# A change to a kernel

A Trainium2 kernel in raw Bass. Each change is traced through the code before it is run; then its result is given, and at the end why.

## The inputs

From the reference program:

~~~python
kernel_name = 'mk_seq_preln_d1_jaxref_r8_7a6895'
_drawn_inputs = setup_inputs
def setup_inputs(seed: int=0):
    np.random.seed(seed)
    _w = jnp.asarray
    def _L0_attn_setup():
        import jax, jax.numpy as jnp
        import numpy as np
        HEAD_SIZE = 64
        key = jax.random.key(seed)
        ks = jax.random.split(key, 5)
        B, N, D, H, E, O = (2, 256, 128, 16, HEAD_SIZE, 128)
        return {'query': jax.random.normal(ks[0], (B, N, D), dtype=jnp.float32), 'Wq': jax.random.normal(ks[1], (H, D, E), dtype=jnp.float32) / np.sqrt(D), 'Wk': jax.random.normal(ks[2], (H, D, E), dtype=jnp.float32) / np.sqrt(D), 'Wv': jax.random.normal(ks[3], (H, D, E), dtype=jnp.float32) / np.sqrt(D), 'Wp': jax.random.normal(ks[4], (H * E, O), dtype=jnp.float32) / np.sqrt(H * E), 'bp': jnp.zeros((O,), dtype=jnp.float32)}
    _L0_attn_in = _L0_attn_setup()
    def _L0_ffn_setup():
        import jax, jax.numpy as jnp
        import numpy as np
        EPS = 1e-06
        N_EXPERTS = 8
        def _rms_norm(x, scale, eps=EPS):
            mean_sq = jnp.mean(x.astype(jnp.float32) ** 2, axis=-1, keepdims=True)
            s = scale.astype(jnp.float32) * jax.lax.rsqrt(mean_sq + eps)
            return x * s.astype(x.dtype)
        def _dist2(x, y):
            nx = jnp.sum(x ** 2, axis=-1)[..., :, None]
            ny = jnp.sum(y ** 2, axis=-1)[..., None, :]
            return nx + ny - 2.0 * (x @ y.T)
        key = jax.random.key(seed)
        ks = jax.random.split(key, 5)
        dim, hidden, E = (128, 256, N_EXPERTS)
        x = jax.random.normal(ks[0], (4, 256, dim), dtype=jnp.float32)
        scale = jnp.ones((dim,), dtype=jnp.float32)
        centroids = jax.random.normal(ks[1], (E, dim), dtype=jnp.float32)
        up_w = jax.random.normal(ks[2], (E, dim, hidden * 2), dtype=jnp.float32) * dim ** (-0.5)
        down_w = jax.random.normal(ks[3], (E, hidden, dim), dtype=jnp.float32) * hidden ** (-0.5)
        return {'x': x, 'scale': scale, 'centroids': centroids, 'up_w': up_w, 'down_w': down_w}
    _L0_ffn_in = _L0_ffn_setup()
    _d = {'L0_attn_query': _L0_attn_in['query'], 'L0_attn_Wq': _L0_attn_in['Wq'], 'L0_attn_Wk': _L0_attn_in['Wk'], 'L0_attn_Wv': _L0_attn_in['Wv'], 'L0_attn_Wp': _L0_attn_in['Wp'], 'L0_attn_bp': _L0_attn_in['bp'], 'L0_ffn_scale': _L0_ffn_in['scale'], 'L0_ffn_centroids': _L0_ffn_in['centroids'], 'L0_ffn_up_w': _L0_ffn_in['up_w'], 'L0_ffn_down_w': _L0_ffn_in['down_w']}
    _x0 = _d['L0_attn_query']
    _d['L0_attn_query'] = jax.random.normal(jax.random.fold_in(jax.random.key(seed), 1), (8, 512, 128), dtype=_x0.dtype)
    del _x0
    return _d
def setup_inputs(seed=0):
    import zlib
    import numpy as np
    out = dict(_drawn_inputs(seed))
    spreads = {'L0_attn_bp': (0.0, 0.1), 'L0_ffn_scale': (1.0, 0.2)}
    factors = {}
    for name, (base, spread) in spreads.items():
        noise = np.random.default_rng([zlib.crc32(name.encode()), seed]).standard_normal(out[name].shape)
        drawn = base * np.exp(spread * noise) if base else spread * noise
        out[name] = jnp.asarray(drawn.astype(out[name].dtype))
    for name, factor in factors.items():
        out[name] = (out[name] * factor).astype(out[name].dtype)
    return out
~~~

## The kernel

This version passes the check below. Parts that the changes do not touch are left out, as marked.

~~~python
from contextlib import ExitStack
import concourse.bass as bass
from concourse import mybir
F32 = mybir.dt.float32
F32R = mybir.dt.float32r
BF16 = mybir.dt.bfloat16
ALU = mybir.AluOpType
ACT = mybir.ActivationFunctionType
AX = mybir.AxisListType
P = 128
class Shapes:
    def __init__(self, x, wq, up_w):
# ... lines 13 to 19 left out
SLOTS = 3
# ... lines 21 to 25 left out
def work_order():
    head = [("xT", 0, 0)] + [(w, p, 0) for p in (0, 1) for w in "qk"]
# ... lines 28 to 39 left out
    assert len(head) == PRE and len(body) == LOOP and LOOP % 2 == 0
    return head, body
def attention(nc, t, dram, sh):
    NB, PAIRS, TILES, N = sh.B, sh.PAIRS, sh.TILES, sh.N
    head_uses, body_uses = work_order()
    bank_of = {("head",) + u[:2]: (1 + i) % 2 for i, u in enumerate(head_uses)}
    bank_of |= {("body",) + u[:2]: (1 + PRE + i) % 2 for i, u in enumerate(body_uses)}
    def use(part, kind, index):
        uses = head_uses if part == "head" else body_uses
        return [u[:2] for u in uses].index((kind, index))
    with ExitStack() as ctx:
        def sb(name, shape, dt=F32):
            return ctx.enter_context(nc.sbuf_tensor(name, shape, dt))
        def pb(name):
            return ctx.enter_context(nc.psum_tensor(name, [P, 512], F32))
        def sem(name):
            return ctx.enter_context(nc.semaphore(name))
        x, ident = t["x"], t["ident"]
        w_raw = sb("w_raw", [P, 3, 1024])
        w_hi = {w: sb(f"W{w}_hi", [P, 1024], F32R) for w in "qkv"}
        w_lo = {w: sb(f"W{w}_lo", [P, 1024], F32R) for w in "qkv"}
        wp = sb("wp", [P, PAIRS, P])
        bp = sb("bp", [P, 1])
        ones = sb("ones", [P, 64])
        stats = sb("stats", [P, TILES, 6])
        pause = sb("pause", [P, 1])
        meanvar = sb("meanvar", [P, TILES, 2])
        varps = sb("varps", [P, TILES])
        rstd = sb("rstd", [P, TILES])
        power = sb("power", [P, TILES])
        xn = sb("xn", [P, TILES, P])
        xT_hi = sb("xT_hi", [P, N], F32R)
        xT_lo = sb("xT_lo", [P, N], F32R)
        V = sb("V", [P, TILES, 1024])
        T1q = sb("T1q", [P, SLOTS, 2, N], F32R)
        T1k = sb("T1k", [P, SLOTS, 2, N], F32R)
        T2q = sb("T2q", [P, SLOTS, 2, N], F32R)
        T2k = sb("T2k", [P, SLOTS, 2, N], F32R)
        negmax = sb("negmax", [P, SLOTS, 2, 4], F32R)
        probs = sb("probs", [P, 2, 2, TILES, N])
        half_sums = sb("half_sums", [P, 2, N])
        prob_sums = sb("prob_sums", [P, 2, 2, N])
        out_T = sb("out_T", [P, PAIRS, N])
        den_rows = sb("den_rows", [P, 2, N])
        den = sb("den", [P, 2, 8])
        rden = sb("rden", [P, 2, 8])
        rden_rows = sb("rden_rows", [P, 2, N])
        last_rden = sb("last_rden", [P, N])
        proj_T = sb("proj_T", [P, N])
        st = [pb("st0"), pb("st1")]
# ... lines 90 to 100 stand in the diff
        s_n1 = [sem(f"den_out{i}") for i in range(2)]
        s_n2 = [sem(f"rden_out{i}") for i in range(2)]
        s_n3 = [sem(f"rden_in{i}") for i in range(2)]
        CR = {"st_done": 24, "exp_done": 2, "av_done": 2, "o_done": 2, "sums_done": 4, "rden_done": 2,
              "proj_done": 1, "proj_copied": 1, "den_done": 2, "scaled": 2, "x1_done": 1, "den_copied": 1}
        def v_sum(name, n):
            return n + CR[name]
        def in_slot(p):
            return len(range(p % SLOTS, PAIRS, SLOTS)), p // SLOTS
        def dma_of_slot(b, p):
            a, k = in_slot(p)
            return 16 * a * b + 16 * (k + 1)
        def pair_before_in_slot(b, p):
            return 8 * b + (p - SLOTS if p >= SLOTS else {0: -2, 1: -1, 2: -3}[p])
        def of_parity(p):
            return len(range(p % 2, PAIRS - 1, 2))
        def wait_work_free(eng, part, kind, index, b):
            i = use(part, kind, index)
            if part == "head" and i < 2:
                return
            if i >= 2:
                prev = [(head_uses if part == "head" else body_uses)[i - 2]]
            else:
                eng.wait_ge(s["hi_done"], 32 * b + 8)
                eng.wait_ge(s["lo_done"], 32 * b + 8)
                eng.wait_ge(s["x1_done"], v_sum("x1_done", b))
                return
            for k, n, ahead in prev:
                bb = b + ahead
                if k in "qk":
                    g = 16 * bb + 2 * n + (k == "k")
                    eng.wait_ge(s["hi_done"], 2 * g + 2)
                    eng.wait_ge(s["lo_done"], 2 * g + 2)
                elif k == "xT":
                    eng.wait_ge(s["xT_lo_done"], bb + 1)
                elif k == "v":
                    eng.wait_ge(s["v_act" if n % 2 == 0 else "v_dve"], 4 * bb + n // 2 + 1)
                elif k == "den" and n == PAIRS - 1:
                    eng.wait_ge(s["last_rden"], bb + 1)
                elif k == "den":
# ... lines 141 to 154 stand in the diff
                if w == "q":
                    sp.dma_start(T2q[0:64, p % SLOTS].bitcast(F32), T1q[0:64, p % SLOTS].bitcast(F32)).then_inc(s_dup_q[p % SLOTS], 16)
                else:
                    sp.dma_start(T1k[64:P, p % SLOTS].bitcast(F32), T1k[0:64, p % SLOTS].bitcast(F32)).then_inc(s_dup_k[p % SLOTS], 16)
            def max_row(p, hh, bb):
                sp.wait_ge(s["max_done"], 64 * bb + 8 * p + 4 * hh + 4)
                sp.dma_start(T2q[64:65, p % SLOTS, hh, :].bitcast(F32).rearrange("o (p j) -> o p j", j=4),
                             negmax[:, p % SLOTS, hh, :].bitcast(F32)).then_inc(s_c[p % SLOTS][hh], 16)
            def sums_out(p, b):
                sp.wait_ge(s["den_copied"], v_sum("den_copied", 7 * b + p + 1))
                for hh in range(2):
                    sp.dma_start(den[64 * hh:64 * hh + 64, p % 2, :],
                                 den_rows[64 * hh:64 * hh + 1, p % 2, :].rearrange("o (q j) -> o q j", j=8)
                                 ).then_inc(s_n1[p % 2], 16)
            def rden_out(p, b):
                sp.wait_ge(s["rden_done"], v_sum("rden_done", 7 * b + p + 1))
                sp.dma_start(dram["rden"][p % 2].rearrange("(q j) -> q j", j=8), rden[:, p % 2, :]
                             ).then_inc(s_n2[p % 2], 16)
            def rden_in(p, b):
                sp.wait_ge(s_n2[p % 2], 16 * of_parity(p) * b + 16 * (p // 2) + 16)
                for hh in range(2):
                    row = dram["rden"][p % 2:p % 2 + 1, 512 * hh:512 * hh + 512]
                    sp.dma_start(rden_rows[64 * hh:64 * hh + 64, p % 2, :], row.to_broadcast([64, 512])
                                 ).then_inc(s_n3[p % 2], 16)
            for p in (0, 1):
                dup("q", p, 0)
# ... lines 181 to 183 left out
            with sp.Fori(0, NB) as b:
                for i in range(8):
                    if i >= 2:
                        rden_out(i - 2, b)
                    if i < 7:
                        max_row(i + 1, 0, b)
                    if i <= 5:
                        dup("q", i + 2, b)
                        dup("k", i + 2, b)
                    if i >= 2:
                        rden_in(i - 2, b)
                    if i < 7:
                        max_row(i + 1, 1, b)
                    if i >= 1:
                        sums_out(i - 1, b)
                dup("q", 0, b + 1)
                rden_out(6, b)
                dup("k", 0, b + 1)
                rden_in(6, b)
                dup("q", 1, b + 1)
                dup("k", 1, b + 1)
                max_row(0, 0, b + 1)
                max_row(0, 1, b + 1)
            for p in (0, 1):
                sp.wait_ge(s_dup_q[p], dma_of_slot(NB, p))
                sp.wait_ge(s_dup_k[p], dma_of_slot(NB, p))
            for hh in range(2):
                sp.wait_ge(s_c[0][hh], dma_of_slot(NB, 0))
# ... lines 212 to 218 stand in the diff
                return work[bank_of[(part, kind, index)]]
            def transpose_x(part, b, bb):
                wait_work_free(pe, part, "xT", 0, b)
                pe.wait_ge(s["ln_done"], TILES * bb + TILES)
                out = bank(part, "xT", 0)
                for tile in range(TILES):
                    mm = pe.transpose(out[:, tile * P:(tile + 1) * P], xn[:, tile, :], ident[:, :])
                mm.then_inc(s["xT_done"], 1)
            def project(part, w, p, b, bb):
                pe.wait_ge(s["xT_hi_done"], bb + 1)
                pe.wait_ge(s["xT_lo_done"], bb + 1)
                wait_work_free(pe, part, w, p, b)
                out, cols = bank(part, w, p), slice(p * P, (p + 1) * P)
                pe.matmul(out[:, :], w_hi[w][:, cols], xT_hi[:, :], start=True, stop=False)
                pe.matmul(out[:, :], w_hi[w][:, cols], xT_lo[:, :], start=False, stop=False)
                pe.matmul(out[:, :], w_lo[w][:, cols], xT_hi[:, :], start=False, stop=True).then_inc(s["qk_done"], 1)
            def values(v, b):
                wait_work_free(pe, "body", "v", v, b)
                out, rows, cols = bank("body", "v", v), slice(v // 2 * P, v // 2 * P + P), slice(v % 2 * 512, v % 2 * 512 + 512)
                pe.matmul(out[:, :], xT_hi[:, rows], w_hi["v"][:, cols], start=True, stop=False)
                pe.matmul(out[:, :], xT_hi[:, rows], w_lo["v"][:, cols], start=False, stop=False)
                pe.matmul(out[:, :], xT_lo[:, rows], w_hi["v"][:, cols], start=False, stop=True).then_inc(s["v_done"], 1)
            def max_scores(p, j, bb, first=False):
                slot, hh = p % SLOTS, j // 4
                if j == 0:
                    g = 16 * bb + 2 * p + 1
# ... lines 245 to 251 left out
            def scores(p, u, b):
# ... lines 253 to 259 left out
                pe.matmul(st[u % 2][:, :], T2k[:, slot, hh, cols], T2q[:, slot, hh, :],
# ... lines 261 to 272 left out
                                   probs[:, p % 2, hh, blk, :], start=(blk == 0), stop=(blk == TILES - 1))
                if blk == TILES - 1:
                    mm.then_inc(s["av_done"], 1)
            def denominators(p, b):
                pe.wait_ge(s["sums_done"], v_sum("sums_done", 16 * b + 2 * p + 2))
                wait_work_free(pe, "body", "den", p, b)
                for hh in range(2):
                    mm = pe.matmul(bank("body", "den", p)[64 * hh:64 * hh + 64, :], ones[:, :],
                                   prob_sums[:, p % 2, hh, :], start=True, stop=True)
                mm.then_inc(s["den_done"], 1)
            def out_project(p, b):
                if p == 0:
                    pe.wait_ge(s["o_done"], v_sum("o_done", 8 * b + 7))
                if p == PAIRS - 1:
                    pe.wait_ge(s["last_scaled"], b + 1)
                else:
                    pe.wait_ge(s["scaled"], v_sum("scaled", 7 * b + p + 1))
                mm = pe.matmul(ob[0][:, :], wp[:, p, :], out_T[:, p, :], start=(p == 0), stop=(p == PAIRS - 1))
                if p == PAIRS - 1:
                    mm.then_inc(s["proj_done"], 1)
            def transpose_out(b):
                pe.wait_ge(s["proj_copied"], v_sum("proj_copied", b + 1))
                wait_work_free(pe, "body", "x1T", 0, b)
                for tile in range(TILES):
                    mm = pe.transpose(bank("body", "x1T", 0)[:, tile * P:(tile + 1) * P],
                                      proj_T[:, tile * P:(tile + 1) * P], ident[:, :])
                mm.then_inc(s["x1T_done"], 1)
# ... lines 300 to 308 stand in the diff
                        scores(i, u, b)
                        if i < 7:
                            max_scores(i + 1, u, b)
                        if i <= 5 and u in PROJECT_AT:
                            project("body", PROJECT_AT[u], i + 2, b, b)
                        if i == 0:
                            for v in VALUES_AT.get(u, ()):
                                values(v, b)
                        if i >= 1 and u in ATTEND_AT:
                            attend(i - 1, ATTEND_AT[u], b)
                        if i >= 1 and u == SUMS_AT:
                            denominators(i - 1, b)
                        if i == 6 and u == 7:
                            transpose_x("body", b, b + 1)
                project("body", "q", 0, b, b + 1)
                attend(7, 0, b)
                project("body", "k", 0, b, b + 1)
                attend(7, 1, b)
                project("body", "q", 1, b, b + 1)
                attend(7, 2, b)
                attend(7, 3, b)
                denominators(7, b)
                project("body", "k", 1, b, b + 1)
                for j in range(6):
                    max_scores(0, j, b + 1)
                    out_project(j, b)
                out_project(6, b)
                out_project(7, b)
                max_scores(0, 6, b + 1)
                max_scores(0, 7, b + 1)
                transpose_out(b)
        @block.scalar
# ... lines 341 to 347 stand in the diff
                              ).then_inc(s["wp_in"], 16)
            act.dma_start(bp[:, :], dram["bp"].rearrange("(o a) -> o a", a=1)).then_inc(s["wp_in"], 16)
            act.sem_inc(s["exp_done"], CR["exp_done"])
# ... lines 351 to 360 stand in the diff
                if part == "body":
                    act.wait_ge(s["qk_done"], 16 * bb)
                act.wait_ge(s["xT_done"], bb + 1)
                nc.scalar.activation(xT_hi[:, :], bank(part, "xT", 0)[:, :], ACT.Copy).then_inc(s["xT_hi_done"], 1)
            def hi(part, w, p, bb):
                if part == "body":
                    prev = pair_before_in_slot(bb, p)
                    act.wait_ge(s["st_done"], v_sum("st_done", 8 * prev + 8))
                act.wait_ge(s["qk_done"], 16 * bb + 2 * p + (w == "k") + 1)
                dst = T1q if w == "q" else T1k
                for hh in range(2):
                    nc.scalar.activation(dst[0:64, p % SLOTS, hh, :],
                                         bank(part, w, p)[64 * hh:64 * hh + 64, :], ACT.Copy
                                         ).then_inc(s["hi_done"], 1)
            def value_copy(v, b):
                act.wait_ge(s["av_done"], v_sum("av_done", 8 * b))
                act.wait_ge(s["v_done"], 8 * b + v + 1)
                nc.scalar.activation(V[:, v // 2, v % 2 * 512:v % 2 * 512 + 512], bank("body", "v", v)[:, :],
                                     ACT.Copy).then_inc(s["v_act"], 1)
            def exponentials(p, u, b):
                hh, blk = u // 4, u % 4
                if u == 0:
                    act.wait_ge(s["av_done"], v_sum("av_done", 8 * b + p - 1))
                    act.wait_ge(s["sums_done"], v_sum("sums_done", 16 * b + 2 * p - 2))
                act.wait_ge(s["st_done"], v_sum("st_done", 64 * b + 8 * p + u + 1))
                nc.scalar.activation(probs[:, p % 2, hh, blk, :], st[u % 2][:, :], ACT.Exp,
                                     scale=0.125).then_inc(s["exp_done"], 1)
            def out_copy(p, b):
                if p == 0:
                    act.wait_ge(s["proj_done"], v_sum("proj_done", b))
                act.wait_ge(s["av_done"], v_sum("av_done", 8 * b + p + 1))
                nc.scalar.activation(out_T[:, p, :], ob[p % 2][:, :], ACT.Copy).then_inc(s["o_done"], 1)
            def den_copy(p, b):
                act.wait_ge(s["rden_done"], v_sum("rden_done", 7 * b + max(p - 1, 0)))
# ... lines 395 to 404 stand in the diff
                        exponentials(i, u, b)
                        if i <= 5 and u in PROJECT_AT:
                            hi("body", PROJECT_AT[u], i + 2, b)
                        if i == 0:
                            for v in VALUES_AT.get(u, ()):
                                if v % 2 == 0:
                                    value_copy(v, b)
                        if i >= 1 and u == 6:
                            out_copy(i - 1, b)
                            den_copy(i - 1, b)
                        if i == 7 and u == 1:
                            x_hi("body", b + 1)
                for w in "qk":
                    hi("body", w, 0, b + 1)
                hi("body", "q", 1, b + 1)
                out_copy(7, b)
                hi("body", "k", 1, b + 1)
                act.wait_ge(s["proj_done"], v_sum("proj_done", b + 1))
                nc.scalar.activation(proj_T[:, :], ob[0][:, :], ACT.Identity, bias=bp[:, 0:1]
                                     ).then_inc(s["proj_copied"], 1)
        @block.vector
        def _(dve):
# ... lines 427 to 433 stand in the diff
            def bank(part, kind, index):
                return work[bank_of[(part, kind, index)]]
            def layer_norm(part, bb, at):
                steps = 3 * bb
                xt = x[:, bass.ds(at, TILES), :]
                for tile in range(TILES):
                    last = nc.vector.bn_stats(stats[:, tile, :], x[:, bass.ds(at + tile, 1), :])
                last.then_inc(s["ln_step"], 1)
                dve.wait_ge(s["ln_step"], steps + 1)
                nc.vector.memset(pause[:, :], 0.0)
                for tile in range(TILES):
                    last = nc.vector.bn_aggr(meanvar[:, tile, :], stats[:, tile, :])
                last.then_inc(s["ln_step"], 1)
                dve.wait_ge(s["ln_step"], steps + 2)
                nc.vector.tensor_scalar(varps[:, :], meanvar[:, :, 1], 1e-5, None, ALU.add).then_inc(s["ln_step"], 1)
            def normalise(part, bb, at):
                dve.wait_ge(s["rstd_ready"], bb + 1)
                if part == "body":
                    dve.wait_ge(s["xT_done"], bb)
                for tile in range(TILES):
                    nc.vector.tensor_scalar(xn[:, tile, :], x[:, bass.ds(at + tile, 1), :], meanvar[:, tile, 0:1],
                                            rstd[:, tile:tile + 1], ALU.subtract, ALU.mult
                                            ).then_inc(s["ln_done"], 1)
            def x_lo(part, bb):
                dve.wait_ge(s["xT_hi_done"], bb + 1)
                nc.vector.tensor_tensor(xT_lo[:, :], bank(part, "xT", 0)[:, :], xT_hi[:, :].bitcast(F32),
                                        ALU.subtract).then_inc(s["xT_lo_done"], 1)
            def lo(part, w, p, bb):
                g = 16 * bb + 2 * p + (w == "k")
                for hh in range(2):
                    dve.wait_ge(s["hi_done"], 2 * g + hh + 1)
                    out = T1q[64:P, p % SLOTS, hh, :] if w == "q" else T2k[0:64, p % SLOTS, hh, :]
                    up = (T1q if w == "q" else T1k)[0:64, p % SLOTS, hh, :]
                    nc.vector.tensor_tensor(out, bank(part, w, p)[64 * hh:64 * hh + 64, :], up.bitcast(F32),
                                            ALU.subtract).then_inc(s["lo_done"], 1)
            def negated_max(p, j, bb):
                dve.wait_ge(s["mx_done"], 64 * bb + 8 * p + j + 1)
                nc.vector.tensor_reduce(negmax[:, p % SLOTS, j // 4, j % 4:j % 4 + 1], mx[j % 2][:, :], AX.X, ALU.max,
                                        negate=True).then_inc(s["max_done"], 1)
            def value_copy(v, b):
                dve.wait_ge(s["av_done"], v_sum("av_done", 8 * b))
                dve.wait_ge(s["v_done"], 8 * b + v + 1)
                nc.vector.tensor_copy(V[:, v // 2, v % 2 * 512:v % 2 * 512 + 512], bank("body", "v", v)[:, :]
                                      ).then_inc(s["v_dve"], 1)
            def reciprocals(p, b):
                dve.wait_ge(s_n1[p % 2], 32 * of_parity(p) * b + 32 * (p // 2) + 32)
                dve.wait_ge(s["scaled"], v_sum("scaled", 7 * b + max(p - 1, 0)))
                nc.vector.reciprocal(rden[:, p % 2, :], den[:, p % 2, :]).then_inc(s["rden_done"], 1)
            def last_reciprocals(b):
                dve.wait_ge(s["den_done"], v_sum("den_done", 8 * b + 8))
                nc.vector.reciprocal(last_rden[:, :], bank("body", "den", 7)[:, :]).then_inc(s["last_rden"], 1)
            def last_scale(b):
                dve.wait_ge(s["o_done"], v_sum("o_done", 8 * b + 8))
# ... lines 487 to 504 stand in the diff
                nxt = TILES * ((b + 1) % NB)
                for i in range(8):
                    order = {u: [("m", u)] for u in range(8)}
                    for u, w in PROJECT_AT.items():
                        order[u] += [("lo", w)]
                    order[1] += [("r", 0)]
                    for u in range(8):
                        for what, n in order.get(u, []):
                            if what == "m" and i < 7:
                                negated_max(i + 1, n, b)
                            if what == "lo" and i <= 5:
                                lo("body", n, i + 2, b)
                            if what == "r" and i >= 2:
                                reciprocals(i - 2, b)
                        if i == 0:
                            for v in VALUES_AT.get(u, ()):
                                if v % 2 == 1:
                                    value_copy(v, b)
                    if i == 3:
                        layer_norm("body", b + 1, nxt)
                    if i == 5:
                        normalise("body", b + 1, nxt)
                    if i == 7:
                        x_lo("body", b + 1)
                for p in (0, 1):
                    for w in "qk":
                        lo("body", w, p, b + 1)
                    if p == 0:
                        reciprocals(6, b)
                for j in range(8):
                    negated_max(0, j, b + 1)
                    if j == 3:
                        last_reciprocals(b)
                        last_scale(b)
                dve.wait_ge(s["x1T_done"], b + 1)
                xb = x[:, bass.ds(TILES * b, TILES), :].rearrange("p t d -> p (t d)")
                nc.vector.tensor_tensor(xb, xb, bank("body", "x1T", 0)[:, :], ALU.add).then_inc(s["x1_done"], 1)
        @block.gpsimd
        def _(pool):
# ... lines 544 to 553 stand in the diff
            def sums(p, hh, b):
                pool.wait_ge(s["exp_done"], v_sum("exp_done", 64 * b + 8 * p + 4 * hh + 4))
                pool.wait_ge(s["sums_done"], v_sum("sums_done", 16 * b + 2 * p + hh))
                pr = probs[:, p % 2, hh]
                nc.gpsimd.tensor_tensor(half_sums[:, :, :], pr[:, 0:2, :], pr[:, 2:4, :], ALU.add
                                        ).then_inc(s["sums_step"], 1)
                pool.wait_ge(s["sums_step"], 16 * b + 2 * p + hh + 1)
                if hh == 0:
                    pool.wait_ge(s["den_done"], v_sum("den_done", 8 * b + p - 1))
                nc.gpsimd.tensor_tensor(prob_sums[:, p % 2, hh, :], half_sums[:, 0, :], half_sums[:, 1, :], ALU.add
                                        ).then_inc(s["sums_done"], 1)
            def scale(p, b):
                pool.wait_ge(s["o_done"], v_sum("o_done", 8 * b + p + 1))
# ... lines 567 to 572 stand in the diff
                for i in range(8):
                    sums(i, 0, b)
                    if i >= 2:
                        scale(i - 2, b)
                    if i == 4:
                        inverse_std(b + 1)
                    sums(i, 1, b)
                scale(6, b)
RUN = 4
class Blocks:
    def __init__(self, sh):
        self.TOKEN_TILES = sh.B * sh.TILES
        self.COUNT = -(-(self.TOKEN_TILES + sh.NE - 1) // RUN) * RUN
        self.REGION_BLOCKS = self.TOKEN_TILES + 1
        self.EMPTY = self.COUNT - self.TOKEN_TILES
        self.ROWS = (sh.NE * self.REGION_BLOCKS + self.EMPTY) * P
        self.WIDTH = 2 * sh.D + 1
def feed_forward(nc, t, dram, sh):
    NB, NE, TILES, N, D = sh.B, sh.NE, sh.TILES, sh.N, sh.D
    CH = sh.F // P
    bl = Blocks(sh)
    RUNS = bl.COUNT // RUN
    I32 = mybir.dt.int32
    with ExitStack() as ctx:
        def sb(name, shape, dt=F32):
            return ctx.enter_context(nc.sbuf_tensor(name, shape, dt))
        def pb(name):
            return ctx.enter_context(nc.psum_tensor(name, [P, 512], F32))
        def sem(name):
            return ctx.enter_context(nc.semaphore(name))
        x, ident = t["x"], t["ident"]
# ... lines 604 to 618 left out
        earlier = sb("earlier", [P, P], BF16)
# ... lines 620 to 650 left out
        rows = sb("rows", [P, 2, TILES, bl.WIDTH])
# ... lines 652 to 679 left out
        names = """small_in up_in down_in up_hi_done down_hi_done weights_split earlier_step power_ready cenT_done cen_split cen_step iota_done const_done rows_x held meansq_ready stats_step route_step place_step
            fill_done empty_out pool_setup ones_done next_done step rstd_ready xn_ready base_ready square_ready
            rrms_ready xr_ready xr_sq_ready xT_done xT_hi_done xT_lo_done dots_done chosen_ready place_done row_ready
            tables_step tables_ready fill_out
            xbT_done xbT_hi_done xbT_lo_done up_done gate_done act_done actT_done act_hi_done act_lo_done down_done
            result_ready""".split()
        s = {n: sem("f_" + n) for n in names}
        s_sent = [sem(f"f_sent{i}") for i in range(2)]
        s_xb = [sem(f"f_xb{i}") for i in range(RUN)]
        s_rest = [sem(f"f_rest{i}") for i in range(RUN)]
        s_out = [sem(f"f_out{i}") for i in range(RUN)]
# ... lines 691 to 693 left out
        out_rows = dram["out"].rearrange("b n d -> (b n) d")
        sorted_rows = dram["sorted"]
        @block.sync
        def _(sp):
            sp.dma_start(cen[:, :], dram["centroids"]).then_inc(s["small_in"], 16)
            sp.dma_start(cen_row[:, :, :], dram["centroids"].rearrange("(o e) d -> o e d", o=1).to_broadcast([P, NE, P])
                         ).then_inc(s["small_in"], 16)
            sp.dma_start(scale_row[:, :], dram["scale"].rearrange("(o d) -> o d", o=1).to_broadcast([P, P])
                         ).then_inc(s["small_in"], 16)
            sp.dma_start(up_raw[:, :].rearrange("d (e f) -> d e f", e=NE), dram["up_w"].rearrange("e d f -> d e f")
                         ).then_inc(s["up_in"], 16)
            sp.dma_start(down_raw[:, :].rearrange("f (c d) -> f c d", d=D),
                         dram["down_w"].rearrange("e (c f) d -> f (e c) d", c=CH)).then_inc(s["down_in"], 16)
# ... lines 707 to 718 left out
            for i in range(2):
                sp.wait_ge(s_sent[i], 16 * TILES * NB // 2)
# ... lines 721 to 753 left out
        def _(pe):
# ... lines 755 to 757 left out
            pe.transpose(turn[1][:, 0:NE], cen[:, :], ident[0:NE, 0:NE]).then_inc(s["cenT_done"], 1)
            def transpose_x(bb):
                pe.wait_ge(s["xr_ready"], TILES * bb + TILES + CR["xr_ready"])
                if not isinstance(bb, int):
                    pe.wait_ge(s["xT_lo_done"], bb)
                for tile in range(TILES):
                    mm = pe.transpose(turn[0][:, tile * P:(tile + 1) * P], xr[:, tile, :], ident[:, :])
                mm.then_inc(s["xT_done"], 1)
            def centroid_products(bb):
                pe.wait_ge(s["xT_lo_done"], bb + 1)
# ... lines 768 to 791 left out
            with pe.Fori(0, NB) as b:
# ... lines 793 to 797 left out
            def transpose_block(r, u):
# ... lines 799 to 802 left out
                pe.transpose(turn[u % 2][:, 0:P], xb[:, u, :], ident[:, :]).then_inc(s["xbT_done"], 1)
# ... lines 804 to 812 left out
            def transpose_hidden(r, u):
# ... lines 814 to 816 left out
                for c in range(CH):
                    mm = pe.transpose(actT[u % 2][:, c * P:(c + 1) * P], act_f[:, u % 2, c * P:(c + 1) * P], ident[:, :])
# ... lines 819 to 858 left out
        def _(act):
            act.wait_ge(s["cenT_done"], 1)
            nc.scalar.activation(cenT_hi[:, :], turn[1][:, 0:NE], ACT.Copy).then_inc(s["cen_split"], 1)
# ... lines 862 to 866 left out
            def x_hi(bb):
                act.wait_ge(s["xT_done"], bb + 1)
                nc.scalar.activation(xT_hi[:, :], turn[0][:, :], ACT.Copy).then_inc(s["xT_hi_done"], 1)
            def rows_x(bb, slot):
                act.wait_ge(s["base_ready"], 2 * bb + 1)
                nc.scalar.activation(rows[:, slot, :, 0:D], xr[:, :, :], ACT.Copy).then_inc(s["rows_x"], 1)
# ... lines 873 to 883 left out
            with act.Fori(0, NB // 2) as r:
                for i in range(2):
                    b = 2 * r + i
                    w = bass.ds(b * sh.F2, sh.F2)
                    nc.scalar.activation(up_hi[:, w], up_raw[:, w], ACT.Copy).then_inc(s["up_hi_done"], 1)
                    w = bass.ds(b * (CH * P), CH * P)
                    nc.scalar.activation(down_hi[:, w], down_raw[:, w], ACT.Copy).then_inc(s["down_hi_done"], 1)
# ... lines 891 to 895 left out
            def xb_hi(r, u):
                q, u = u // RUN, u % RUN
                act.wait_ge(s["xbT_done"], RUN * (r + q) + u + 1 + CR["xbT_done"])
                nc.scalar.activation(xbT_hi[:, u % 2, :], turn[u % 2][:, 0:P], ACT.Copy).then_inc(s["xbT_hi_done"], 1)
# ... lines 900 to 904 left out
            def hidden_hi(r, u):
                act.wait_ge(s["actT_done"], RUN * r + u + 1)
                nc.scalar.activation(act_hi[:, u % 2, :], actT[u % 2][:, 0:sh.F], ACT.Copy).then_inc(s["act_hi_done"], 1)
# ... lines 908 to 922 left out
        def _(dve):
# ... lines 924 to 942 left out
            def normalise(bb, at, slot):
                dve.wait_ge(s["rstd_ready"], bb + 1)
# ... lines 945 to 961 left out
            def x_lo(bb):
                dve.wait_ge(s["xT_hi_done"], bb + 1)
                nc.vector.tensor_tensor(xT_lo[:, :], turn[0][:, :], xT_hi[:, :].bitcast(F32), ALU.subtract
                                        ).then_inc(s["xT_lo_done"], 1)
# ... lines 966 to 1028 left out
            with dve.Fori(0, NB // 2) as r:
                for i in range(2):
                    b = 2 * r + i
                    nxt = TILES * ((b + 2) % NB)
# ... lines 1033 to 1064 left out
            for part, (back, size) in enumerate(((0, CH * P), (BEHIND, sh.F2))):
# ... lines 1066 to 1112 left out
        def _(pool):
# ... lines 1114 to 1116 left out
            def inverse_std(bb):
                pool.wait_ge(s["stats_step"], 3 * bb + 3)
                nc.gpsimd.tensor_tensor(rstd[:, :], varps[:, :], power[:, :], ALU.pow).then_inc(s["rstd_ready"], 1)
# ... lines 1120 to 1122 left out
            def residual(bb, at, slot, earlier_sent=None):
# ... lines 1124 to 1126 left out
                nc.gpsimd.tensor_copy(rows[:, slot, :, 2 * D:bl.WIDTH].rearrange("p t o -> p (t o)").bitcast(I32),
                                      token[:, bass.ds(at, TILES)]).then_inc(s["base_ready"], 1)
                nc.gpsimd.tensor_tensor(rows[:, slot, :, D:2 * D], x[:, bass.ds(at, TILES), :], xn[:, slot, :, :], ALU.add
# ... lines 1130 to 1135 left out
            def send(b, slot):
# ... lines 1137 to 1140 left out
                for tile in range(TILES):
                    nc.gpsimd.indirect_dma_start(
                        sorted_rows[:, :], bass.IndirectOffsetOnAxis(ap=row_of[:, slot, tile:tile + 1], axis=0),
                        rows[:, slot, tile, :], None).then_inc(s_sent[slot], 16)
# ... lines 1145 to 1148 left out
            nc.gpsimd.iota(token[:, :], pattern=[[P, bl.TOKEN_TILES]], base=0, channel_multiplier=1
                           ).then_inc(s["iota_done"], 1)
            nc.gpsimd.iota(block_no_int[:, :], pattern=[[1, bl.COUNT]], base=0, channel_multiplier=0
                           ).then_inc(s["iota_done"], 1)
            pool.wait_ge(s["pool_setup"], 2)
            nc.gpsimd.affine_select(out=earlier_f[:, :], in_=earlier_f[:, :], compare_op=ALU.is_gt, fill=0.0, base=0,
                                    pattern=[[1, P]], channel_multiplier=-1).then_inc(s["iota_done"], 1)
# ... lines 1156 to 1158 left out
            def two_batches(r, first=False):
                for i in range(2):
                    b = 2 * r + i
                    inverse_std(b + 2)
                    residual(b + 1, TILES * ((b + 1) % NB), 1 - i, None if first and i == 0 else r + i)
# ... lines 1164 to 1167 left out
            with pool.Fori(1, NB // 2) as r:
# ... lines 1169 to 1182 left out
def _sorted_shape(dram):
    bl = Blocks(Shapes(dram["x"], dram["Wq"], dram["up_w"]))
    return [bl.ROWS, bl.WIDTH]
def build(nc, dram):
    sh = Shapes(dram["x"], dram["Wq"], dram["up_w"])
    with ExitStack() as ctx:
        x = ctx.enter_context(nc.sbuf_tensor("x_all", [P, sh.B * sh.TILES, P], F32))
        ident = ctx.enter_context(nc.sbuf_tensor("ident", [P, P], F32))
        attention(nc, {"x": x, "ident": ident}, dram, sh)
        feed_forward(nc, {"x": x, "ident": ident}, dram, sh)
# ... lines 1193 to 1197 left out
def kernel(**inputs):
# ... lines 1199 to 1202 left out
    arrays, dram = {}, {}
    for name, given in _INS.items():
        a = _np.ascontiguousarray(inputs[given])
        arrays[f"in_{name}"] = a
        dram[name] = nc.dram_tensor(f"in_{name}", a.shape, mybir.dt.from_np(a.dtype), kind="ExternalInput").ap()
    shape = arrays["in_x"].shape
    dram["out"] = nc.dram_tensor("out_x", shape, F32, kind="ExternalOutput").ap()
    dram["rden"] = nc.dram_tensor("rden_rows_dram", [2, 2 * shape[1]], F32, kind="Internal").ap()
    sorted_shape = _sorted_shape(dram)
    dram["sorted"] = nc.dram_tensor("sorted_rows_dram", sorted_shape, F32, kind="Internal").ap()
    build(nc, dram)
    return _run(nc, [arrays], core_ids=[0]).results[0]["out_x"]
~~~

## The check

Each version is built for the chip and then run in the instruction-level simulator with its race detector on. The run must end, and the outputs must be finite and agree with the reference within bounds. A version can fail by a data race, a semaphore race, a deadlock, NaN or inf, wrong values, a read of memory that it has not written, or a refusal by the build. The simulator fills memory that was never written with NaN and refuses most reads of bytes that still belong to an earlier tile.

## Change 1, to the kernel above

~~~diff
--- before.py
+++ after.py
@@ -90,11 +90,12 @@
         mx = [pb("mx0"), pb("mx1")]
         ob = [pb("ob0"), pb("ob1")]
         work = [pb("work0"), pb("work1")]
-        names = """x_in w_in wp_in w_hi_done w_lo_done setup ln_step ln_done rstd_ready xT_done xT_hi_done xT_lo_done
+        names = """x0_in x_in wp_in w_hi_done w_lo_done setup ln_step ln_done rstd_ready xT_done xT_hi_done xT_lo_done
             qk_done hi_done lo_done v_done v_act v_dve mx_done max_done st_done exp_done av_done o_done
             den_done den_copied rden_done sums_step sums_done scaled proj_done proj_copied x1T_done
-            x1_done ident_zero T2k_zero last_rden last_scaled""".split()
+            x1_done ident_step T2k_zero last_rden last_scaled""".split()
         s = {n: sem(n) for n in names}
+        s_w = {w: sem(f"w{w}_in") for w in "qkv"}
         s_dup_q = [sem(f"dup_q{i}") for i in range(SLOTS)]
         s_dup_k = [sem(f"dup_k{i}") for i in range(SLOTS)]
         s_c = [[sem(f"max_row{i}{j}") for j in range(2)] for i in range(SLOTS)]
@@ -141,14 +142,14 @@
                     eng.wait_ge(s["den_copied"], v_sum("den_copied", 7 * bb + n + 1))
                 else:
                     eng.wait_ge(s["x1_done"], v_sum("x1_done", bb + 1))
-        SETUP = 5
+        SETUP = 4
         block = ctx.enter_context(nc.Block())
         @block.sync
         def _(sp):
             rows = dram["x"].rearrange("b (t p) d -> p (b t) d", p=P)
             for b in range(NB):
                 tiles = slice(TILES * b, TILES * b + TILES)
-                sp.dma_start(x[:, tiles, :], rows[:, tiles, :]).then_inc(s["x_in"], 16)
+                sp.dma_start(x[:, tiles, :], rows[:, tiles, :]).then_inc(s["x_in" if b else "x0_in"], 16)
             def dup(w, p, bb):
                 g = 16 * bb + 2 * p + (w == "k")
                 sp.wait_ge(s["hi_done"], 2 * g + 2)
@@ -212,7 +213,6 @@
         @block.tensor
         def _(pe):
             pe.wait_ge(s["setup"], SETUP)
-            pe.wait_ge(s["w_lo_done"], 3)
             for n in ("st_done", "av_done", "den_done", "proj_done"):
                 pe.sem_inc(s[n], CR[n])
             def bank(part, kind, index):
@@ -300,9 +300,13 @@
             transpose_x("head", 0, 0)
             for p in (0, 1):
                 for w in "qk":
+                    if p == 0:
+                        pe.wait_ge(s["w_lo_done"], "qkv".index(w) + 1)
                     project("head", w, p, 0, 0)
             for j in range(8):
                 max_scores(0, j, 0, first=True)
+            pe.wait_ge(s["w_lo_done"], 3)
+            pe.wait_ge(s["wp_in"], 48)
             with pe.Fori(0, NB) as b:
                 for i in range(8):
                     for u in range(8):
@@ -341,7 +345,7 @@
         def _(act):
             for n, w in enumerate("qkv"):
                 act.dma_start(w_raw[:, n, :].rearrange("d (h e) -> d h e", h=sh.H),
-                              dram["W" + w].rearrange("h d e -> d h e")).then_inc(s["w_in"], 16)
+                              dram["W" + w].rearrange("h d e -> d h e")).then_inc(s_w[w], 16)
             for hh in range(2):
                 act.dma_start(wp[64 * hh:64 * hh + 64, :, :],
                               dram["Wp"].rearrange("(e p hh) o -> hh e p o", p=PAIRS, hh=2)[hh]
@@ -351,10 +355,9 @@
             act.sem_inc(s["o_done"], CR["o_done"])
             act.sem_inc(s["proj_copied"], CR["proj_copied"])
             act.sem_inc(s["den_copied"], CR["den_copied"])
-            act.wait_ge(s["w_in"], 48)
-            for n, w in enumerate("qkv"):
-                nc.scalar.activation(w_hi[w][:, :], w_raw[:, n, :], ACT.Copy).then_inc(s["w_hi_done"], 1)
-            act.wait_ge(s["wp_in"], 48)
+            def weights_hi(w):
+                act.wait_ge(s_w[w], 16)
+                nc.scalar.activation(w_hi[w][:, :], w_raw[:, "qkv".index(w), :], ACT.Copy).then_inc(s["w_hi_done"], 1)
             def bank(part, kind, index):
                 return work[bank_of[(part, kind, index)]]
             def x_hi(part, bb):
@@ -395,10 +398,14 @@
                 act.wait_ge(s["den_done"], v_sum("den_done", 8 * b + p + 1))
                 nc.scalar.activation(den_rows[:, p % 2, :], bank("body", "den", p)[:, :], ACT.Copy
                                      ).then_inc(s["den_copied"], 1)
+            weights_hi("q")
             x_hi("head", 0)
+            weights_hi("k")
             for p in (0, 1):
                 for w in "qk":
                     hi("head", w, p, 0)
+            weights_hi("v")
+            act.wait_ge(s["wp_in"], 48)
             with act.Fori(0, NB) as b:
                 for i in range(8):
                     for u in range(8):
@@ -427,7 +434,6 @@
             for n in ("rden_done", "x1_done"):
                 dve.sem_inc(s[n], CR[n])
             nc.vector.memset(T2k[64:P].bitcast(F32), 0.0).then_inc(s["T2k_zero"], 1)
-            nc.vector.memset(T2q[64:P].bitcast(F32), 0.0).then_inc(s["setup"], 1)
             nc.vector.memset(ones[:, :], 1.0).then_inc(s["setup"], 1)
             dve.wait_ge(s["T2k_zero"], 1)
             nc.vector.memset(T2k[64:65].bitcast(F32), 1.0).then_inc(s["setup"], 1)
@@ -487,18 +493,22 @@
                 dve.wait_ge(s["last_rden"], b + 1)
                 nc.vector.tensor_tensor(out_T[:, 7, :], out_T[:, 7, :], last_rden[:, :], ALU.mult
                                         ).then_inc(s["last_scaled"], 1)
-            dve.wait_ge(s["x_in"], 16 * NB)
-            layer_norm("head", 0, 0)
-            dve.wait_ge(s["w_in"], 48)
-            for n, w in enumerate("qkv"):
+            def weights_lo(w):
+                n = "qkv".index(w)
                 dve.wait_ge(s["w_hi_done"], n + 1)
                 nc.vector.tensor_tensor(w_lo[w][:, :], w_raw[:, n, :], w_hi[w][:, :].bitcast(F32), ALU.subtract
                                         ).then_inc(s["w_lo_done"], 1)
+            dve.wait_ge(s["x0_in"], 16)
+            layer_norm("head", 0, 0)
             normalise("head", 0, 0)
+            weights_lo("q")
             x_lo("head", 0)
+            weights_lo("k")
             for p in (0, 1):
                 for w in "qk":
                     lo("head", w, p, 0)
+            weights_lo("v")
+            dve.wait_ge(s["x_in"], 16 * (NB - 1))
             for j in range(8):
                 negated_max(0, j, 0)
             with dve.Fori(0, NB) as b:
@@ -544,10 +554,10 @@
             for n in ("sums_done", "scaled"):
                 pool.sem_inc(s[n], CR[n])
             nc.gpsimd.memset(power[:, :], -0.5).then_inc(s["setup"], 1)
-            nc.gpsimd.memset(ident[:, :], 0.0).then_inc(s["ident_zero"], 1)
-            pool.wait_ge(s["ident_zero"], 1)
+            nc.gpsimd.memset(ident[:, :], 0.0).then_inc(s["ident_step"], 1)
+            pool.wait_ge(s["ident_step"], 1)
             nc.gpsimd.affine_select(out=ident[:, :], in_=ident[:, :], compare_op=ALU.not_equal, fill=1.0, base=0,
-                                    pattern=[[-1, P]], channel_multiplier=1).then_inc(s["setup"], 1)
+                                    pattern=[[-1, P]], channel_multiplier=1).then_inc(s["ident_step"], 1)
             def inverse_std(bb):
                 pool.wait_ge(s["ln_step"], 3 * bb + 3)
                 nc.gpsimd.tensor_tensor(rstd[:, :], varps[:, :], power[:, :], ALU.pow).then_inc(s["rstd_ready"], 1)
@@ -567,6 +577,8 @@
                 pool.wait_ge(s_n3[p % 2], 32 * of_parity(p) * b + 32 * (p // 2) + 32)
                 nc.gpsimd.tensor_tensor(out_T[:, p, :], out_T[:, p, :], rden_rows[:, p % 2, :], ALU.mult
                                         ).then_inc(s["scaled"], 1)
+            pool.wait_ge(s["ident_step"], 2)
+            nc.gpsimd.memset(T2q[64:P].bitcast(F32), 0.0).then_inc(s["setup"], 1)
             pool.wait_ge(s["setup"], SETUP)
             inverse_std(0)
             with pool.Fori(0, NB) as b:
~~~

### Trace

1. The hunks, in order.
- Names: `x0_in` is added, `ident_zero` becomes `ident_step`, and `s_w` adds three semaphores. `w_in` leaves the list.
- `SETUP` goes from 5 to 4.
- Sync: the DMA of batch 0 increments `x0_in`, the other batches increment `x_in`.
- Tensor head: the early `w_lo_done >= 3` is removed. Waits for 1 and 2 come before the p = 0 projections; waits for 3 and for `wp_in` 48 come before the loop.
- Scalar: each weight DMA has its own semaphore, `weights_hi` is spread through the head, and the `wp_in` wait moves down.
- Vector: the `T2q[64:P]` memset is removed, `weights_lo` is spread out, and the x waits are split.
- GpSimd: `affine_select` increments `ident_step`; a wait for 2 and the `T2q[64:P]` memset are added.

2. Semaphore names and number. The new names are `wq_in`, `wk_in`, `wv_in` and `x0_in`; `wp_in` is a different string. The attention set is 38 names, plus 3 for `s_w`, 3 + 3 + 6 for dups and max rows, and 6 for `s_n1` to `s_n3`, which makes 59. The Trainium skill, in its overview, gives 256 semaphores per core. `w_in` now has no printed increment; its two printed waits, on scalar and on vector, are both deleted, so nothing printed waits on it.

3. Does `setup` reach 4? Increments: `power` memset 1, `ones` 1, `T2k[64:65]` 1, new `T2q[64:P]` memset 1. The total is exactly 4, so `pe.wait_ge(s["setup"], SETUP)` and GpSimd's wait both need every increment. There is no subset of increments that could meet the wait.

4. Is `ident` finished when the tensor engine transposes? `affine_select` no longer counts in `setup`. GpSimd does `pool.wait_ge(s["ident_step"], 2)` before the T2q memset. The value 2 requires both the zero memset and the select, and the select is issued only after the wait for 1, so 1 can come only from the memset. `setup` = 4 therefore includes an increment issued after `ident` completed. The order reaches `pe.transpose(... ident[:, :])`. Closed by the wait for 2. The same `setup` wait covers `power` before `inverse_std(0)`.

5. The moved T2q memset. It writes partitions 64 to 127, 3 × 2 × 512 fp32 elements, in SBUF, which GpSimd can write; memset is listed among its operations. Later writers of those partitions are `max_row` DMAs into `T2q[64:65]`. Could the first one land before the memset? It waits for `max_done`, which comes from `negated_max`, which waits `mx_done`, which the tensor engine increments only after `setup` 4. The chain holds.

The dup q DMA writes `T2q[0:64]`, and it is also behind `hi_done`, from scalar copies behind `qk_done`, again after `setup`. The `scores` reads of T2q come on the tensor engine after `setup`. On the vector side, `lo` writes `T1q[64:P]` or `T2k[0:64]`, never T2q. The T2k zero and one memsets keep their `T2k_zero` wait between them, although the T2q memset that stood between is gone; `ones` touches another buffer.

6. x loading. NB = 8 and TILES = 4. Batch 0 gives `x0_in` = 16; batches 1 to 7 give `x_in` = 112. The head waits `x0_in` 16, then `layer_norm("head", 0, 0)` and `normalise` read tiles 0 to 3 only. The first body read, at i = 3 of b = 0, is tiles 4 to 7; `dve.wait_ge(s["x_in"], 16 * (NB - 1))` stands before the loop, needing all seven DMAs. At b = 7, `nxt` is 0, covered by `x0_in`. The residual add at b = 0 writes tiles 0 to 3, on vector, after both waits. No other engine in the printed attention block reads `x`.

7. Weight split data. Scalar: `act.wait_ge(s_w[w], 16)` precedes the copy of that third of `w_raw`; each semaphore has one DMA, so 16 means it has landed. The Trainium skill on DMA warns that several in-flight DMAs sharing a semaphore blur partial counts; one each avoids that. Calls come in order q, k, v, so `w_hi_done` is 1, 2, 3. ScalarE is strict FIFO, as the PSUM page states for its queue. `weights_lo` waits n + 1 = 1, 2, 3, and its read of `w_raw` is ordered behind the DMA through the scalar copy. Vector calls are also q, k, v, giving `w_lo_done` 1, 2, 3.

8. Tensor reads of weights. `project("head", "q", 0)` follows the wait for 1, k0 follows the wait for 2; q1 and k1 reuse those. `w_hi` is covered too, because `w_lo` is computed after `w_hi_done`. `w_hi["v"]` and `w_lo["v"]` are read in `values`, inside the loop, after the wait for 3. `wp` is read in `out_project`, after the tensor engine's `wp_in` 48: two wp DMAs and one bp DMA total 48. `bp` is read by scalar in the loop, after its own wait.

9. Does the interleaving deadlock? Run the head.
- Vector: memsets, layer norm, then `normalise` waits `rstd_ready` 1. GpSimd needs `setup` 4: two from vector already issued, two its own. It proceeds.
- Tensor: `transpose_x` needs `ln_done` 4, with no weight wait before it. `xT_done` = 1.
- Scalar: `weights_hi("q")`, `x_hi` on `xT_done` 1, `weights_hi("k")`.
- Vector: `weights_lo("q")` on 1, `x_lo` on `xT_hi_done` 1, `weights_lo("k")` on 2, which scalar reaches after `x_hi`.
- Tensor: q0 on `w_lo_done` 1 and `xT_lo_done` 1; k0 on 2. q1 needs q0's `hi_done` 2 and `lo_done` 2; k1 needs k0's 4 and 4.
- Scalar `hi` for q0, k0, q1, k1 need `qk_done` 1 to 4; vector `lo` follows each half.
- Scalar then does `weights_hi("v")`, vector `weights_lo("v")` on 3. Tensor may already stand in `max_scores` waiting for vector, but the scalar copy needs nothing from tensor after `qk_done` 4. Vector passes, reaches `negated_max`, and tensor advances.
No cycle. The waits inside `max_scores` are left out, but its `negated_max` partners still run in order j = 0 to 7.

10. Work banks in the head. xT is bank 1, q0 bank 0, k0 bank 1, q1 bank 0, k1 bank 1. k0 overwrites xT only after `xT_lo_done` 1; `x_lo` itself follows `xT_hi_done`, so both readers are through. The added weight operations touch SBUF only, so no new PSUM access exists.

11. Credits. Tensor's `sem_inc` of `st_done` and the others now comes earlier, but still before all tensor matmuls. Their waits use `v_sum` with the same constants, so the counts agree.

12. Weighing. No fault is found. The riskiest new accesses are the `ident` reads with the select no longer in `setup`, closed by `pool.wait_ge(s["ident_step"], 2)` ahead of the counted T2q memset, and the head projections on early weights, closed by `w_lo_done` 1 and 2 in matching order. The forecast is that the version passes.

Verdict before the run: it passes the check (chance of passing: 94 in 100).

### Result

The version passed the check.

## Why change 1 passed

A near version failed with a data race:

~~~text
RaceCondition: Serialization hazard (Pool instruction with Q7 core 4 writing SBUF partitions 64-79 then Pool instruction with Q7 core 0 writing SBUF partitions 64-79): the earlier instruction is Pool instruction #8 and engine Pool is only synchronized with Pool instructions through #6 when the current instruction issues; two Q7 cores both reading, or both writing, the same 16 SBUF partitions at the same time can corrupt data and hang the Pool engine (seen on trn2 hardware). Make the Pool engine wait for the earlier instruction's completion before it issues the current one.
Earlier instruction:
[cut]
~~~

From that version to this one:

~~~diff
--- before.py
+++ after.py
@@ -94,5 +94,5 @@
             qk_done hi_done lo_done v_done v_act v_dve mx_done max_done st_done exp_done av_done o_done
             den_done den_copied rden_done sums_step sums_done scaled proj_done proj_copied x1T_done
-            x1_done ident_zero T2k_zero last_rden last_scaled""".split()
+            x1_done ident_step T2k_zero last_rden last_scaled""".split()
         s = {n: sem(n) for n in names}
         s_w = {w: sem(f"w{w}_in") for w in "qkv"}
@@ -143,5 +143,5 @@
                 else:
                     eng.wait_ge(s["x1_done"], v_sum("x1_done", bb + 1))
-        SETUP = 5
+        SETUP = 4
         block = ctx.enter_context(nc.Block())
         @block.sync
@@ -555,8 +555,8 @@
                 pool.sem_inc(s[n], CR[n])
             nc.gpsimd.memset(power[:, :], -0.5).then_inc(s["setup"], 1)
-            nc.gpsimd.memset(ident[:, :], 0.0).then_inc(s["ident_zero"], 1)
-            pool.wait_ge(s["ident_zero"], 1)
+            nc.gpsimd.memset(ident[:, :], 0.0).then_inc(s["ident_step"], 1)
+            pool.wait_ge(s["ident_step"], 1)
             nc.gpsimd.affine_select(out=ident[:, :], in_=ident[:, :], compare_op=ALU.not_equal, fill=1.0, base=0,
-                                    pattern=[[-1, P]], channel_multiplier=1).then_inc(s["setup"], 1)
+                                    pattern=[[-1, P]], channel_multiplier=1).then_inc(s["ident_step"], 1)
             def inverse_std(bb):
                 pool.wait_ge(s["ln_step"], 3 * bb + 3)
@@ -578,4 +578,5 @@
                 nc.gpsimd.tensor_tensor(out_T[:, p, :], out_T[:, p, :], rden_rows[:, p % 2, :], ALU.mult
                                         ).then_inc(s["scaled"], 1)
+            pool.wait_ge(s["ident_step"], 2)
             nc.gpsimd.memset(T2q[64:P].bitcast(F32), 0.0).then_inc(s["setup"], 1)
             pool.wait_ge(s["setup"], SETUP)
~~~

The riskiest place is the `T2q[64:P]` memset, moved from Vector to GpSimd behind `affine_select`. The select covers `ident` from partition 0, so Q7 core 4 writes partitions 64-79. The memset starts at 64; cores count from the operand's start, so core 0 writes 64-79. The two instructions touch different buffers but the same partitions, with different cores.

The near version issued the memset with only `pool.wait_ge(s["ident_zero"], 1)` before it. Its message has core 4 then core 0 writing 64-79, Pool synchronised only through #6. The part of it shown names no source line: #6 is likely the `ident` memset and #8 the select. Here the select increments `ident_step` and `pool.wait_ge(s["ident_step"], 2)` precedes the memset; `SETUP` falls to 4 because the select left `setup`. The later `pool.wait_ge(s["setup"], SETUP)` also holds `inverse_std(0)`, again from partition 0, behind the memset.

The deciding rule, that two cores must not both write the same 16 partitions at once, comes from the message. The Trainium skill's GPSIMD page says consecutive Pool instructions are no barrier between cores, and warns of reads of another core's writes. Before change 1 the T2q memset was on Vector, so no such pair existed there.

On a chip. No chip run of this version is shown, and a pass in the simulator leaves that open.

The trace in hindsight. The forecast was right. Recounted: 38 names and 59 semaphores, `setup` 4, `x_in` 112, `wp_in` 48. Step 4 found the deciding wait but used it only to order `ident` before the tensor transposes. The near version counted the select in `setup` with `SETUP = 5`, so it had that order already; the wait's own work is between Q7 cores. Step 5 checked who writes T2q and whether GpSimd may, but never compared start partitions 0 and 64, so step 12 ranked the wrong access as riskiest. Step 9 relied on unprinted waits inside `max_scores`; the pass settles that doubt for the simulator.

To carry over. When a memset is moved onto GpSimd, compare its start partition with those of its Pool neighbours; if different Q7 cores would write the same 16 partitions, look for a wait on the earlier instruction's completion, even when the buffers differ.
